# Drain of the attention pipeline: last-head softmax masked after the exponential on VectorE, and the last pair slots and tail reordered on PE, ScalarE and VectorE

A Trainium2 kernel in raw Bass, reviewed for correctness before it was run.

## The reference

~~~python
import numpy as np
import jax
import jax.numpy as jnp
def _softmax(x, axis=-1):
    return jax.nn.softmax(x, axis=axis)
def _gelu(x):
    return jax.nn.gelu(x, approximate=True)
def _silu(x):
    return jax.nn.silu(x)
def _sigmoid(x):
    return jax.nn.sigmoid(x)
def _layernorm(x, axis=-1, eps=1e-05):
    m = jnp.mean(x, axis=axis, keepdims=True)
    v = jnp.var(x, axis=axis, keepdims=True)
    return (x - m) / jnp.sqrt(v + eps)
def _scatter_add(tgt, idx, src, axis=0):
    return tgt.at[idx].add(src)
def _segment_sum(src, seg, n):
    return jax.ops.segment_sum(src, seg, n)
kernel_name = 'mk_seq_preln_d1_jaxref_r8_e2c8a8'
def setup_inputs(seed: int=0):
    np.random.seed(seed)
    _w = jnp.asarray
    def _L0_attn_setup():
        import jax, jax.numpy as jnp
        import numpy as np
        B, N, DIM = (4, 128, 128)
        H, DH, ORDER = (16, 64, 3)
        MAXREL = 64
        INNER = H * DH
        VOCAB = 2 * MAXREL + 1
        SCALE = DH ** (-0.5)
        TOPK = int(0.25 * N)
        key = jax.random.key(seed)
        ks = jax.random.split(key, 8)
        s = 0.02
        return {'x': jax.random.normal(ks[0], (B, N, DIM), jnp.float32), 'Wqkv': jax.random.normal(ks[1], (3 * INNER, DIM), jnp.float32) * s, 'bqkv': jnp.zeros((3 * INNER,), jnp.float32), 'Wout': jax.random.normal(ks[2], (DIM, INNER), jnp.float32) * s, 'bout': jnp.zeros((DIM,), jnp.float32), 'rel_k_emb': jax.random.normal(ks[3], (VOCAB, DH), jnp.float32) * s, 'rel_v_emb': jax.random.normal(ks[4], (VOCAB, DH), jnp.float32) * s, 'alphas_raw': jax.random.normal(ks[5], (ORDER, H), jnp.float32) * 0.5}
    _L0_attn_in = _L0_attn_setup()
    def _L0_ffn_setup():
        import jax, jax.numpy as jnp
        import numpy as np
        B, S, IN, OUT, E, R = (8, 512, 128, 128, 8, 8)
        LORA_ALPHA = 16
        SCALING = LORA_ALPHA / R
        key = jax.random.key(seed)
        k = jax.random.split(key, 6)
        x = jax.random.normal(k[0], (B, S, IN), dtype=jnp.float32)
        base_w = jax.random.normal(k[1], (OUT, IN), dtype=jnp.float32) * 0.02
        base_b = jnp.zeros((OUT,), dtype=jnp.float32)
        lora_A = jax.random.normal(k[2], (IN, R), dtype=jnp.float32) * 0.02
        lora_B = jax.random.normal(k[3], (E, R, OUT), dtype=jnp.float32) * 0.02
        router_w = jax.random.normal(k[4], (E, IN), dtype=jnp.float32) * 0.02
        router_b = jnp.zeros((E,), dtype=jnp.float32)
        return {'x': x, 'base_w': base_w, 'base_b': base_b, 'lora_A': lora_A, 'lora_B': lora_B, 'router_w': router_w, 'router_b': router_b}
    _L0_ffn_in = _L0_ffn_setup()
    _d = {'L0_attn_x': _L0_attn_in['x'], 'L0_attn_Wqkv': _L0_attn_in['Wqkv'], 'L0_attn_bqkv': _L0_attn_in['bqkv'], 'L0_attn_Wout': _L0_attn_in['Wout'], 'L0_attn_bout': _L0_attn_in['bout'], 'L0_attn_rel_k_emb': _L0_attn_in['rel_k_emb'], 'L0_attn_rel_v_emb': _L0_attn_in['rel_v_emb'], 'L0_attn_alphas_raw': _L0_attn_in['alphas_raw'], 'L0_ffn_base_w': _L0_ffn_in['base_w'], 'L0_ffn_base_b': _L0_ffn_in['base_b'], 'L0_ffn_lora_A': _L0_ffn_in['lora_A'], 'L0_ffn_lora_B': _L0_ffn_in['lora_B'], 'L0_ffn_router_w': _L0_ffn_in['router_w'], 'L0_ffn_router_b': _L0_ffn_in['router_b']}
    _x0 = _d['L0_attn_x']
    _d['L0_attn_x'] = jax.random.normal(jax.random.fold_in(jax.random.key(seed), 1), (8, 256, 128), dtype=_x0.dtype)
    del _x0
    return _d
def reference(L0_attn_x, L0_attn_Wqkv, L0_attn_bqkv, L0_attn_Wout, L0_attn_bout, L0_attn_rel_k_emb, L0_attn_rel_v_emb, L0_attn_alphas_raw, L0_ffn_base_w, L0_ffn_base_b, L0_ffn_lora_A, L0_ffn_lora_B, L0_ffn_router_w, L0_ffn_router_b):
    def _L0_attn_ref(x, Wqkv, bqkv, Wout, bout, rel_k_emb, rel_v_emb, alphas_raw):
        import jax, jax.numpy as jnp
        import numpy as np
        B, N, DIM = (4, 128, 128)
        H, DH, ORDER = (16, 64, 3)
        MAXREL = 64
        INNER = H * DH
        VOCAB = 2 * MAXREL + 1
        SCALE = DH ** (-0.5)
        TOPK = int(0.25 * N)
        b, n, _ = x.shape
        qkv = x @ Wqkv.T + bqkv
        q, k, v = jnp.split(qkv, 3, axis=-1)
        to_heads = lambda t: t.reshape(b, n, H, DH).transpose(0, 2, 1, 3)
        q, k, v = (to_heads(q), to_heads(k), to_heads(v))
        scores = jnp.einsum('bhid,bhjd->bhij', q, k) * SCALE
        coords = jnp.arange(n)
        dist = jnp.clip(coords[:, None] - coords[None, :], -MAXREL, MAXREL) + MAXREL
        rel_k = rel_k_emb[dist]
        scores = scores + jnp.einsum('bhid,ijd->bhij', q, rel_k)
        top_vals = jax.lax.top_k(scores, TOPK)[0]
        threshold = top_vals[..., -1:]
        scores = jnp.where(scores < threshold, -jnp.inf, scores)
        attn = jax.nn.softmax(scores, axis=-1)
        rel_v = rel_v_emb[dist]
        alphas = jax.nn.sigmoid(alphas_raw)
        res = jnp.zeros_like(v)
        v_curr = v
        for i in range(ORDER):
            a_v = jnp.einsum('bhij,bhjd->bhid', attn, v_curr)
            if i == 0:
                a_v = a_v + jnp.einsum('bhij,ijd->bhid', attn, rel_v)
            v_curr = a_v
            res = res + alphas[i][None, :, None, None] * v_curr
        out = res.transpose(0, 2, 1, 3).reshape(b, n, INNER)
        return out @ Wout.T + bout
    def _L0_ffn_ref(x, base_w, base_b, lora_A, lora_B, router_w, router_b):
        import jax, jax.numpy as jnp
        import numpy as np
        B, S, IN, OUT, E, R = (8, 512, 128, 128, 8, 8)
        LORA_ALPHA = 16
        SCALING = LORA_ALPHA / R
        result = jnp.einsum('bsd,od->bso', x, base_w) + base_b
        logits = jnp.einsum('bsd,ed->bse', x, router_w) + router_b
        gating = jax.nn.softmax(logits, axis=-1).astype(jnp.bfloat16)
        mid = jnp.einsum('bsd,dr->bsr', x, lora_A)
        lora_out = jnp.einsum('bsr,erd,bse->bsd', mid, lora_B, gating.astype(jnp.float32))
        return result + lora_out * SCALING
    x = L0_attn_x
    x = x + _L0_attn_ref(_layernorm(x, axis=-1), L0_attn_Wqkv, L0_attn_bqkv, L0_attn_Wout, L0_attn_bout, L0_attn_rel_k_emb, L0_attn_rel_v_emb, L0_attn_alphas_raw)
    x = x + _L0_ffn_ref(_layernorm(x, axis=-1), L0_ffn_base_w, L0_ffn_base_b, L0_ffn_lora_A, L0_ffn_lora_B, L0_ffn_router_w, L0_ffn_router_b)
    return x
_drawn_inputs = setup_inputs
def setup_inputs(seed=0):
    import zlib
    import numpy as np
    out = dict(_drawn_inputs(seed))
    spreads = {'L0_attn_bqkv': (0.0, 0.1),
     'L0_attn_bout': (0.0, 0.1),
     'L0_ffn_base_b': (0.0, 0.1),
     'L0_ffn_router_b': (0.0, 0.8)}
    factors = {'L0_attn_rel_k_emb': 5.604,
     'L0_attn_rel_v_emb': 6.806,
     'L0_attn_alphas_raw': 3.668,
     'L0_ffn_lora_A': 6.4,
     'L0_ffn_lora_B': 6.238,
     'L0_ffn_router_w': 8.0}
    for name, (base, spread) in spreads.items():
        noise = np.random.default_rng([zlib.crc32(name.encode()), seed]).standard_normal(out[name].shape)
        drawn = base * np.exp(spread * noise) if base else spread * noise
        out[name] = jnp.asarray(drawn.astype(out[name].dtype))
    for name, factor in factors.items():
        out[name] = (out[name] * factor).astype(out[name].dtype)
    return out
~~~

## The kernel before

This version passed the check below.

Parts that the change does not touch are left out, as marked.

~~~python
import numpy as np
import concourse.bass as bass
from concourse import mybir
from contextlib import ExitStack
def preln_attention_ffn(nc: bass.Bass, x_d, wqkv_d, bqkv_d, wout_d, bout_d, relk_d, relv_d, relvc_d, alphas_d,
                        wffn_d, bffn_d, lorab_d, out_d):
    f32, bf16 = mybir.dt.float32, mybir.dt.bfloat16
    ALU, ACT = mybir.AluOpType, mybir.ActivationFunctionType
    AX = mybir.AxisListType
    B, N, DIM = x_d.shape
    P = 128
    VOCAB, DH = relv_d.shape
    MAXREL = (VOCAB - 1) // 2
    NP = wqkv_d.shape[1] // (3 * P)
    ORDER = alphas_d.shape[1] // NP
    TOPK = 32
    ROUNDS = TOPK // 8
    SCALE = DH ** -0.5
    E_ = 8
    R_ = lorab_d.shape[0] // E_
    SCALING = 16 / R_
    EPS = 1e-5
    T = N // P
    TILES = B * T
    PAIRS = B * NP
    HEADS = 2 * PAIRS
    LOW = -3.0e38
    PENALTY = 1.0e30
    STEEP = 2.0 ** 64
    WIN = 192
    FILL = MAXREL - 1
    DYN = P + FILL
    ROW = 2 * DYN + P
    LEFT = MAXREL
    AROW = 2 * WIN + 2 * MAXREL
    REST = E_ + R_
    FFN = DIM + REST
    DRING = 4
    band_d = [nc.dram_tensor(f"band_scratch{i}", (P, 2 * ROW), f32).ap() for i in range(2)]
    diag_d = [nc.dram_tensor(f"diag_scratch{i}", (P, AROW), f32).ap() for i in range(DRING)]
    ctx = ExitStack()
    with ctx:
        def sb(name, shape, dt=f32):
            return ctx.enter_context(nc.sbuf_tensor(name, shape, dt))
        def sem(name):
            return ctx.enter_context(nc.semaphore(name))
# ... lines 47 to 110 left out
        def pb(name):
            return ctx.enter_context(nc.psum_tensor(name, [P, 512], f32))
# ... lines 113 to 158 left out
        def reach(eng, semaphore, value):
            if value > 0:
                eng.wait_ge(semaphore, value)
        def ring(eng, semaphores, i):
            if i >= 0:
                eng.wait_ge(semaphores[i % len(semaphores)], 16 * (i // len(semaphores) + 1))
        SLOTS = range(-3, PAIRS + 4)
        MADE = 1 + 1 + 1 + 4 + 1 + 1 + 1 + 1 + 1
        INSIDE = B - 2
        DONE = TILES - T
        GROUPS = TILES // 4
        @block.sync
        def _(sp):
# ... lines 172 to 199 left out
            def send_a(g):
# ... lines 201 to 205 left out
                dst = bass.AP(diag_d[g % DRING].tensor, LEFT, [[AROW, P], [WIN, T], [1, WIN]])
                sp.dma_start(dst, src).then_inc(diag_out[g % DRING], 16)
            def fetch_diagonals(g):
                p = g // 2
# ... lines 210 to 246 left out
        def _(pool):
# ... lines 248 to 257 left out
            pool.wait_ge(made, 7)
            nc.gpsimd.tensor_scalar(mask[:, :, 1, :], mask[:, :, 1, :], -1.0, 1.0, ALU.mult, ALU.mult).then_inc(made, 1)
            nc.gpsimd.memset(bffn[:, DIM + E_:FFN], 0.0).then_inc(made, 1)
            nc.gpsimd.memset(warm[:], 1.0).then_inc(made, 1)
            nc.gpsimd.memset(halves[:], -0.5).then_inc(made, 1)
            nc.gpsimd.memset(eps[:], EPS).then_inc(made, 1)
            def add_skew(g):
# ... lines 265 to 267 left out
                near = bass.AP(s_sb[g % 4][:].tensor, 0, [[T * N, P], [N + MAXREL, T], [1, WIN]])
                nc.gpsimd.tensor_tensor(near, near, skew[p % 2][:, g % 2, :, :], ALU.add).then_inc(s_added, 1)
            def negative_max(g):
                pool.wait_ge(top_step, 14 * g + 2)
                reach(pool, exp_done, T * (g - 1))
                nc.gpsimd.tensor_scalar(nmax[g % 2][:], top8[g % 2][:, :, 0], -1.0, 1.0, ALU.mult,
                                        ALU.mult).then_inc(nmax_done, 1)
            def scale_limit(g):
                pool.wait_ge(top_step, 14 * (g + 1))
                reach(pool, ramp_done, T * (g - 1))
                nc.gpsimd.tensor_scalar(limit[g % 2][:], top8[g % 2][:, :, TOPK - 1], STEEP, 1.0, ALU.mult,
                                        ALU.mult).then_inc(limit_done, 1)
            def fill_band(p):
                pool.wait_ge(band_saved, 2 * (p + 1))
                edges = bass.AP(band[p % 2][:].tensor, FILL, [[2 * T * DYN, P], [T * DYN, 2], [2 * P - 1, 2], [0, FILL]])
                beyond = bass.AP(band[p % 2][:].tensor, 0, [[2 * T * DYN, P], [T * DYN, 2], [FILL + 2 * P, 2], [1, FILL]])
                nc.gpsimd.tensor_scalar(beyond, edges, 1.0, 1.0, ALU.mult, ALU.mult).then_inc(band_filled, 1)
            def add_penalty(g):
                pool.wait_ge(ramp_done, T * (g + 1))
                nc.gpsimd.tensor_tensor(s_sb[g % 4][:], s_sb[g % 4][:], pen[g % 2][:], ALU.subtract).then_inc(pen_added, 1)
            def normalise(g):
                pool.wait_ge(rinv_done, g + 1)
                for t in range(T):
                    nc.gpsimd.tensor_scalar(a_sb[g % 3][:, t, :], a_sb[g % 3][:, t, :], rinv[g % 2][:, t:t + 1], 1.0,
                                            ALU.mult, ALU.mult).then_inc(normed, 1)
            def clip_block(p):
                pool.wait_ge(t_saved, 2 * p + 2)
                reach(pool, r1_ready, 2 * (p - 1))
                src = bass.AP(aT[p % 4][:].tensor, MAXREL, [[2 * T * N, P], [T * N, 2], [N + MAXREL, T], [1, MAXREL]])
                nc.gpsimd.tensor_tensor(clip[p % 2][:], src, mask[:], ALU.mult).then_inc(clipped, 1)
            def scale_wout(hp, a, e):
                pool.wait_ge(alpha_done, 1)
                pool.wait_ge(wout_in, 16 * 2)
                for i in range(a, e):
                    nc.gpsimd.tensor_scalar(wk[:, i, hp, :], wout[:, hp, :], al[:, hp, i:i + 1], 1.0, ALU.mult,
                                            ALU.mult).then_inc(wk_done, 1)
            def second_variance(b):
                i = slice(T * b, T * (b + 1))
                pool.wait_ge(row_stats, 2 * TILES + 2 * T * (b + 1))
                nc.gpsimd.tensor_scalar(rstd[:, i], mv[:, i, 1], EPS, 1.0, ALU.add, ALU.mult).then_inc(var2_done, 1)
                nc.gpsimd.tensor_scalar(shift[:, i], mv[:, i, 0], -1.0, 1.0, ALU.mult, ALU.mult).then_inc(var2_done, 1)
            def second_scale(b):
                i = slice(T * b, T * (b + 1))
                pool.wait_ge(var2_done, 2 * (b + 1))
                nc.gpsimd.tensor_tensor(rstd[:, i], rstd[:, i], halves[:], ALU.pow).then_inc(rstd2_done, 1)
            def second_shift(b):
                i = slice(T * b, T * (b + 1))
                pool.wait_ge(rstd2_done, b + 1)
                nc.gpsimd.tensor_tensor(shift[:, i], shift[:, i], rstd[:, i], ALU.mult).then_inc(shift_done, 1)
            def second_normal(b, t):
                i = T * b + t
# ... lines 319 to 386 left out
            clip_block(q)
            pool.wait_ge(normed, T * HEADS)
            for i, (a, e) in enumerate(((0, T * INSIDE // 2), (T * INSIDE // 2, T * INSIDE), (T * INSIDE, DONE))):
                pool.wait_ge(f_saved, i + 1)
# ... lines 391 to 394 left out
        def _(act):
# ... lines 396 to 400 left out
            def save_xnT(g):
                act.wait_ge(xnT_ready, g + 1)
                nc.scalar.copy(xnT[:, g * 4 * P:(g + 1) * 4 * P], ps_y[:]).then_inc(xnT_saved, 1)
            def save_aT(g):
                p = g // 2
                act.wait_ge(t_ready, g + 1)
                reach(act, r3_ready, 2 * (p - 3))
                nc.scalar.copy(aT[p % 4][:, g % 2, :, :].rearrange("p c n -> p (c n)"), ps_a[:]).then_inc(t_saved, 1)
            def ramp(g):
                act.wait_ge(limit_done, g + 1)
                reach(act, pen_added, g - 1)
                for t in range(T):
                    nc.scalar.activation(pen[g % 2][:, t, :], s_sb[g % 4][:, t, :], ACT.Relu, bias=limit[g % 2][:, t:t + 1],
                                         scale=-STEEP).then_inc(ramp_done, 1)
            def exponent(g):
                act.wait_ge(pen_added, g + 1)
                act.wait_ge(nmax_done, g + 1)
                reach(act, t_ready, g - 2)
                ring(act, diag_out, g - 3)
                reach(act, rinv_done, g - 1)
                for t in range(T):
                    nc.scalar.activation(a_sb[g % 3][:, t, :], s_sb[g % 4][:, t, :], ACT.Exp, bias=nmax[g % 2][:, t:t + 1],
                                         scale=1.0, accum_out=rsum[g % 2][:, t:t + 1]).then_inc(exp_done, 1)
            def save_queries(p):
                hp = p % NP
                if p == 0:
                    act.wait_ge(q0_ready, 1)
                else:
                    act.wait_ge(qk_ready, p + 1)
                reach(act, s_ready, 2 * (p - 2))
                nc.scalar.activation(q_sb[p % 3][:], ps_qk[:, 0:N], ACT.Identity, bias=bqkv[:, hp, 0:1],
                                     scale=1.0).then_inc(qk_saved, 1)
                if p == 0:
                    act.wait_ge(qk_ready, 1)
                ps_k = ps_a[:, 0:N] if p == 0 else ps_qk[:, N:2 * N]
                nc.scalar.activation(k_sb[p % 3][:], ps_k, ACT.Identity, bias=kcol[:, hp:hp + 1],
                                     scale=SCALE).then_inc(qk_saved, 1)
            def save_band(p):
                for h in range(2):
                    ring(act, band_out, 2 * p + h - 4)
                    act.wait_ge(p_ready, 2 * p + h + 1)
                    nc.scalar.copy(band[p % 2][:, h, FILL:FILL + 2 * P], ps_p[h][:, 0:2 * P]).then_inc(band_saved, 1)
            def save_scores(p):
                for h in range(2):
                    act.wait_ge(s_ready, 2 * p + h + 1)
                    reach(act, exp_done, T * (2 * p + h - 3))
                    nc.scalar.copy(s_sb[(2 * p + h) % 4][:].rearrange("p t n -> p (t n)"), ps_s[h][:]).then_inc(s_saved, 1)
            def save_diagonals(p):
                act.wait_ge(g_ready, p + 1)
                reach(act, r1_ready, 2 * (p - 1))
                nc.scalar.copy(diagT[p % 2][:].rearrange("p h t n -> p (h t n)"), ps_d[:]).then_inc(g_saved, 1)
            def save_values(p):
                act.wait_ge(v_ready, p + 1)
                reach(act, r1_ready, 2 * (p - 1))
                nc.scalar.copy(v_sb[p % 2][:].rearrange("p t d -> p (t d)"), ps_v[:, 0:N]).then_inc(v_saved, 1)
            def save_first(p, r1):
                hp = p % NP
                act.wait_ge(r1_ready, 2 * p + 2)
                reach(act, proj_done, p - 2)
                for t in range(T):
                    nc.scalar.activation(r1T[p % 3][:, t * P:(t + 1) * P], r1[:, t * P:(t + 1) * P], ACT.Identity,
                                         bias=rcol[:, hp, t:t + 1], scale=1.0).then_inc(r1_saved, 1)
            def save_second(p):
                act.wait_ge(r2_ready, 2 * p + 2)
                reach(act, proj_done, p - 1)
                nc.scalar.copy(r2T[p % 2][:], ps_r2[:, 0:N]).then_inc(r2_saved, 1)
            def save_third(p):
                act.wait_ge(r3_ready, 2 * p + 2)
                reach(act, proj_done, p - 1)
                nc.scalar.copy(r3T[p % 2][:], ps_r3[:, 0:N]).then_inc(r3_saved, 1)
            def save_rows(q):
                i = q - 2
                a, e = (0 if on(q - 2) else 1), (2 if on(q - 3) else 1)
# ... lines 474 to 488 left out
            def second_steps(q):
                b = q // NP - 2
                if 0 <= b < INSIDE and q % NP == 1:
                    save_ynT(b)
                if 0 <= b < INSIDE and q % NP in (2, 3):
                    save_layer(b, q % NP - 2)
            def save_projection(b):
                act.wait_ge(proj_done, NP * (b + 1))
                reach(act, y_done, b)
                nc.scalar.copy(yp_sb[:].rearrange("p t d -> p (t d)"), ps_y[:, 0:T * DIM]).then_inc(yp_saved, 1)
            def slot(q):
                if on(q - 1):
                    ramp(2 * q - 1)
                if on(q + 3):
                    save_queries(q + 3)
                if on(q + 2):
                    save_band(q + 2)
                late = not on(q + 3)
                if late:
                    save_diagonals(q - 2)
                if on(q - 1):
                    exponent(2 * q - 1)
                    save_aT(2 * q - 2)
                if on(q - 2) and not late:
                    save_diagonals(q - 2)
                if on(q + 1):
                    save_scores(q + 1)
                if on(q):
                    ramp(2 * q)
                if on(q - 3):
                    save_second(q - 3)
                if on(q - 4):
                    save_third(q - 4)
                if on(q - 2):
                    save_first(q - 2, ps_r1)
                second_steps(q)
                if late:
                    save_aT(2 * q - 1)
                    save_values(q - 1)
                if on(q):
                    exponent(2 * q)
                if on(q - 1) and not late:
                    save_aT(2 * q - 1)
                    save_values(q - 1)
                if on(q - 2):
                    save_rows(q)
                if q >= NP + 3 and q % NP == 3:
                    save_projection(q // NP - 1)
            def gate_weights(i, a, e):
                act.wait_ge(lmax_done, i + 1)
                nc.scalar.activation(gate[:, a:e, :], gate[:, a:e, :], ACT.Exp).then_inc(gate_exp, 1)
            def save_zT(i, a, e):
                act.wait_ge(zT_ready, i + 1)
                nc.scalar.mul(zT[:, a:e, :].rearrange("p b n -> p (b n)"), ps_z[i][:, 0:(e - a) * P],
# ... lines 543 to 545 left out
            save_queries(0)
            act.wait_ge(var_done, 2)
            nc.scalar.activation(std[:, 4:TILES], mv[:, 4:TILES, 1], ACT.Sqrt).then_inc(std_done, 1)
            for q in (-2, -1):
                save_band(q + 2)
                if on(q + 1):
                    save_scores(q + 1)
                save_queries(q + 3)
            act.wait_ge(late_in, 16 * 8)
            nc.scalar.activation(al[:], al[:], ACT.Exp, scale=-1.0).then_inc(alpha_exp, 1)
            act.wait_ge(relv_done, 2 * T + 1)
            for q in range(0, PAIRS):
                slot(q)
                if 0 <= q < GROUPS - 1:
                    save_xnT(q + 1)
            save_values(PAIRS - 1)
            save_ynT(INSIDE)
            q = PAIRS
            save_diagonals(q - 2)
            save_aT(2 * q - 2)
            exponent(2 * q - 1)
            save_second(q - 3)
            save_third(q - 4)
            save_first(q - 2, ps_r1)
            save_rows(q)
            save_aT(2 * q - 1)
            save_second(q - 2)
            gate_weights(0, 0, DONE)
            nc.scalar.activation(warm[:, 0:1], warm[:, 0:1], ACT.Sqrt).then_inc(warmed, 1)
            save_third(q - 3)
            act.wait_ge(r3_ready, 2 * (q - 3))
            save_rows_of(1, (q - 1) % 2, q)
            save_third(q - 2)
            save_diagonals(q - 1)
            save_first(q - 1, ps_s1)
            act.wait_ge(r2_ready, 2 * (q - 2))
            save_rows_of(0, (q - 1) % 2, q + 1)
            save_zT(0, 0, 4)
            save_second(q - 1)
            act.wait_ge(r3_ready, 2 * (q - 2))
            save_rows_of(1, q % 2, q + 2)
            save_zT(1, 4, B - 1)
            save_third(q - 1)
            act.wait_ge(row_stats, 4 * TILES)
            nc.scalar.activation(std[:, DONE:TILES], mv[:, DONE:TILES, 1], ACT.Sqrt, bias=eps[:, 0:1]).then_inc(last_root, 1)
            act.wait_ge(warmed, 1)
            nc.scalar.activation(warm[:, 0:1], warm[:, 0:1], ACT.Exp).then_inc(warmed, 1)
            act.wait_ge(last_f, 2 * T)
            nc.scalar.copy(ffn[:, DONE:TILES, 0:DIM], ps_p0[:, 0:T * DIM].rearrange("p (t c) -> p t c", t=T)
                           ).then_inc(last_f_saved, 1)
            gate_weights(1, DONE, TILES)
            save_zT(2, B - 1, B)
        @block.vector
        def _(dve):
            steps = [0]
            def own(ins):
                steps[0] += 1
                ins.then_inc(dve_p, 1)
# ... lines 604 to 614 left out
            def normal_rows(a, e):
                own(nc.vector.reciprocal(rstd[:, a:e], std[:, a:e]))
                for i in range(a, e):
                    nc.vector.tensor_scalar(xn[:, i, :], x_sb[:, i, :], mv[:, i, 0:1], rstd[:, i:i + 1],
                                            ALU.subtract, ALU.mult).then_inc(xn_done, 1)
            moments(0, 4)
            dve.wait_ge(std_done, 1)
            normal_rows(0, 4)
            dve.wait_ge(relk_in, 32)
            own(nc.vector.tensor_scalar(relkt[:, 0, :], relk[:, 0:P], relk[:, P:VOCAB], None, ALU.subtract))
            nc.vector.tensor_scalar(relkt[:, 1, :], relk[:, 1:VOCAB], relk[:, 0:1], None, ALU.subtract).then_inc(relk_done, 1)
            dve.wait_ge(cols_in, 16)
            nc.vector.tensor_scalar(kcol[:], bqkv[:, :, 1], SCALE, None, ALU.mult).then_inc(cols_done, 1)
            moments(4, TILES)
            dve.wait_ge(std_done, 2)
            normal_rows(4, TILES)
            dve.wait_ge(late_in, 16 * 8)
            for t in range(T):
                nc.vector.tensor_scalar(rcol[:, :, t], bqkv[:, :, 2], relvc[:, t:t + 1], None, ALU.add).then_inc(relv_done, 1)
                nc.vector.tensor_tensor(relv[:, t, :], relv[:, t, :], edge[:, t, :], ALU.subtract).then_inc(relv_done, 1)
            nc.vector.tensor_tensor(clipv[:], edge[:, 1, :], edge[:, 0, :], ALU.subtract).then_inc(relv_done, 1)
            STEPS = T * (2 * ROUNDS - 1)
            def divide(g):
                dve.wait_ge(exp_done, T * (g + 1))
                reach(dve, normed, T * (g - 1))
                nc.vector.reciprocal(rinv[g % 2][:], rsum[g % 2][:]).then_inc(rinv_done, 1)
            def top(g):
                m, s = top8[g % 2], s_sb[g % 4]
                step = STEPS * g
                dve.wait_ge(s_added, g + 1)
                reach(dve, nmax_done, g - 1)
                reach(dve, limit_done, g - 1)
                for n in range(ROUNDS):
# ... lines 648 to 653 left out
                    if n < ROUNDS - 1:
                        for t in range(T):
# ... lines 656 to 659 left out
                            step += 1
                    if n == 2 and g > 0:
                        divide(g - 1)
            def add_projection(b):
                i = slice(T * b, T * (b + 1))
                dve.wait_ge(proj_done, NP * (b + 1))
                nc.vector.tensor_tensor(y_sb[:, i, :], ps_y[:, 0:T * DIM].rearrange("p (t c) -> p t c", t=T), y_sb[:, i, :],
                                        ALU.add).then_inc(y_done, 1)
            def row_moments(b):
                n = 2 * TILES + 2 * T * b
                dve.wait_ge(y_done, b + 1)
                for t in range(T):
                    nc.vector.bn_stats(stats[:, T * b + t, :], y_sb[:, T * b + t, :]).then_inc(row_stats, 1)
                for t in range(T):
                    dve.wait_ge(row_stats, n + t + 1)
                    nc.vector.bn_aggr(mv[:, T * b + t, :], stats[:, T * b + t, :]).then_inc(row_stats, 1)
            def mask_last(g):
                dve.wait_ge(top_step, STEPS * (g + 1))
                dve.wait_ge(pen_added, g - 1)
                for t in range(T):
                    own(nc.vector.tensor_scalar(pen[g % 2][:, t, :], s_sb[g % 4][:, t, :], top8[g % 2][:, t, TOPK - 1:TOPK],
                                                PENALTY, ALU.is_lt, ALU.mult))
                nc.vector.tensor_tensor(s_sb[g % 4][:], s_sb[g % 4][:], pen[g % 2][:], ALU.subtract).then_inc(pen_added, 1)
            def normalise_last(g):
                dve.wait_ge(rinv_done, g + 1)
                for t in range(T):
                    nc.vector.tensor_scalar(a_sb[g % 3][:, t, :], a_sb[g % 3][:, t, :], rinv[g % 2][:, t:t + 1], None,
                                            ALU.mult).then_inc(normed, 1)
            def add_bias(a, e):
                dve.wait_ge(layer_saved, e)
                nc.vector.tensor_tensor(ffn[:, a:e, 0:DIM + E_], ffn[:, a:e, 0:DIM + E_],
                                        bffn[:, 0:DIM + E_].unsqueeze(1).to_broadcast([P, e - a, DIM + E_]), ALU.add
                                        ).then_inc(f_saved, 1)
            def add_layer_bias(a, e):
                dve.wait_ge(f_ready, 1)
                nc.vector.tensor_tensor(ffn[:, a:e, :], ps_s0[:, 0:T * FFN].rearrange("p (t c) -> p t c", t=T),
                                        bffn[:].unsqueeze(1).to_broadcast([P, T, FFN]), ALU.add).then_inc(f_saved, 1)
            def gate_logits(a, e, logits):
                own(nc.vector.tensor_reduce(lmax[:, a:e], logits, AX.X, ALU.max))
                nc.vector.tensor_tensor(gate[:, a:e, :], logits, lmax[:, a:e].unsqueeze(2).to_broadcast([P, e - a, E_]),
                                        ALU.subtract).then_inc(lmax_done, 1)
            def low_rank(i, a, e, middle):
                n = e - a
                dve.wait_ge(gate_exp, i + 1)
                own(nc.vector.tensor_reduce(gsum[:, a:e], gate[:, a:e, :], AX.X, ALU.add))
                own(nc.vector.reciprocal(ginv[:, a:e], gsum[:, a:e]))
                own(nc.vector.tensor_tensor(gbf[:, a:e, :], gate[:, a:e, :],
                                            ginv[:, a:e].unsqueeze(2).to_broadcast([P, n, E_]), ALU.mult))
                nc.vector.tensor_tensor(z_sb[:, a:e, :, :], gbf[:, a:e, :].unsqueeze(3).to_broadcast([P, n, E_, R_]),
                                        middle.unsqueeze(2).to_broadcast([P, n, E_, R_]), ALU.mult).then_inc(z_done, 1)
            def send_rows(i, a, e, tiles=range(T)):
                dve.wait_ge(by_done, (2, 3, 4)[i])
                for t in tiles:
                    dve.wait_ge(l_ready, T * i + t + 1)
                    nc.vector.tensor_tensor(o_sb[:, T * a + t:T * e:T, :],
                                            ps_l[T * i + t][:, 0:(e - a) * DIM].rearrange("p (i d) -> p i d", d=DIM),
                                            y_sb[:, T * a + t:T * e:T, :], ALU.add).then_inc(o_done, 1)
            for g in range(HEADS):
                top(g)
                if g == 0:
                    dve.wait_ge(alpha_exp, 1)
                    own(nc.vector.tensor_scalar(al[:], al[:], 1.0, None, ALU.add))
                    nc.vector.reciprocal(al[:], al[:]).then_inc(alpha_done, 1)
                q = g // 2
                if g % 2 == 1 and q >= NP + 4 and q % NP == 4:
                    row_moments(q // NP - 1)
            mask_last(HEADS - 1)
            dve.wait_ge(ffn_in, 64)
            add_bias(0, T * INSIDE // 2)
            divide(HEADS - 1)
            normalise_last(HEADS - 1)
            add_bias(T * INSIDE // 2, T * INSIDE)
            add_layer_bias(T * INSIDE, DONE)
            dve.wait_ge(f_saved, 3)
            gate_logits(0, DONE, ffn[:, 0:DONE, DIM:DIM + E_])
            low_rank(0, 0, DONE, ffn[:, 0:DONE, DIM + E_:FFN])
            add_projection(B - 1)
            row_moments(B - 1)
            dve.wait_ge(last_root, 1)
            own(nc.vector.reciprocal(rstd[:, DONE:TILES], std[:, DONE:TILES]))
            for i in range(DONE, TILES):
                nc.vector.tensor_scalar(yn[:, i, :], y_sb[:, i, :], mv[:, i, 0:1], rstd[:, i:i + 1],
                                        ALU.subtract, ALU.mult).then_inc(last_yn, 1)
            dve.wait_ge(ynT_ready, B)
            nc.vector.tensor_copy(ynT[:, DONE * P:TILES * P], ps_y[:, 0:T * P]).then_inc(last_ynT, 1)
            send_rows(0, 0, 4, (0,))
# ... lines 746 to 753 left out
        def _(pe):
            mm, transpose = nc.tensor.matmul, nc.tensor.transpose
            def normal_columns(g):
# ... lines 757 to 760 left out
                last.then_inc(xnT_ready, 1)
            def attention_columns(g):
                pe.wait_ge(normed, T * (g + 1))
                reach(pe, t_saved, g)
                for c in range(T):
                    for t in range(T):
                        last = transpose(ps_a[:, c * N + t * P:c * N + (t + 1) * P],
                                         a_sb[g % 3][:, t, c * P:(c + 1) * P], ident[:])
                last.then_inc(t_ready, 1)
            def queries_and_keys(p):
                b, hp = divmod(p, NP)
# ... lines 772 to 782 left out
                mm(ps_k, wqkv[:, hp, P:2 * P], xnT[:, b * N:(b + 1) * N], start=True,
                   stop=True).then_inc(qk_ready, 1)
            def values(p):
                b, hp = divmod(p, NP)
                pe.wait_ge(qk_saved, 2 * past(p + 4))
# ... lines 788 to 805 left out
            def scores(p):
                pe.wait_ge(qk_saved, 2 * p + 2)
                reach(pe, s_saved, 2 * p)
                for t in range(T):
                    for h in range(2):
# ... lines 811 to 813 left out
                        if t == T - 1:
                            last.then_inc(s_ready, 1)
            def diagonal_columns(p):
                for g in (2 * p, 2 * p + 1):
                    ring(pe, diag_in, g)
# ... lines 819 to 823 left out
            def value_part(p, r1):
                pe.wait_ge(v_saved, p + 1)
                pe.wait_ge(t_saved, 2 * p + 2)
                for c in range(T):
                    for h in range(2):
                        d = slice(h * DH, (h + 1) * DH)
                        mm(r1[d, 0:N], v_sb[p % 2][:, c, d], aT[p % 4][:, h, c, :], start=(c == 0), stop=False)
            def relative_part(p, r1):
                pe.wait_ge(g_saved, p + 1)
                pe.wait_ge(clipped, p + 1)
# ... lines 834 to 837 left out
                for h in range(2):
                    d = slice(h * DH, (h + 1) * DH)
                    mm(r1[d, MAXREL:MAXREL + P], clipv[:], clip[p % 2][:, h, :, :].rearrange("p t n -> p (t n)"),
                       start=False, stop=True).then_inc(r1_ready, 1)
            def first_power(p):
                pe.wait_ge(g_saved, p + 1)
                value_part(p, ps_r1)
                relative_part(p, ps_r1)
            def next_power(ps, r, i, p, ready):
                for c in range(T):
                    for h in range(2):
                        d = slice(h * DH, (h + 1) * DH)
                        last = mm(ps[d, 0:N], r[:, i, c, d], aT[p % 4][:, h, c, :], start=(c == 0), stop=(c == T - 1))
                        if c == T - 1:
                            last.then_inc(ready, 1)
            def project(p, parts=range(ORDER)):
                b, hp = divmod(p, NP)
                pe.wait_ge(wk_done, ORDER * min(p + 1, NP))
                for i in parts:
# ... lines 857 to 870 left out
                    if i == ORDER - 1:
                        last.then_inc(proj_done, 1)
            def second_power(p):
                pe.wait_ge(rows_saved, p + 1 if p < PAIRS - 1 else p + 2)
                pe.wait_ge(band_saved, 2 * past(p + 5))
                reach(pe, r2_saved, p)
                next_power(ps_r2, rows[p % 2], 0, p, r2_ready)
            def third_power(p):
                pe.wait_ge(rows_saved, p + 2 if p < PAIRS - 1 else p + 3)
                pe.wait_ge(band_saved, 2 * past(p + 6))
                reach(pe, r3_saved, p)
                next_power(ps_r3, rows[(p + 1) % 2], 1, p, r3_ready)
            def powers_back(q):
                pe.wait_ge(r1_saved, 2 * past(q - 2))
                reach(pe, r2_saved, q - 2)
# ... lines 886 to 906 left out
                mm(ps_p1[:, N:N + FFN], ynT[:, i * P:(i + 1) * P], wffn[:], start=True, stop=True).then_inc(layer_ready, 1)
            def second_steps(q):
                b = q // NP - 2
                if 0 <= b < INSIDE and q % NP == 1:
                    second_columns(b)
                if 0 <= b < INSIDE and q % NP in (2, 3):
                    layer(b, q % NP - 2)
            def slot(q):
                second_steps(q)
                if on(q + 3):
                    queries_and_keys(q + 3)
                if on(q + 2):
                    relative_keys(q + 2)
                if on(q + 1):
                    scores(q + 1)
                late = not on(q + 3)
                if late:
                    diagonal_columns(q - 2)
                if on(q - 1):
                    attention_columns(2 * q - 2)
                if on(q - 2) and not late:
                    diagonal_columns(q - 2)
                if on(q - 3):
                    second_power(q - 3)
                if on(q - 4):
                    third_power(q - 4)
                if on(q - 2):
                    first_power(q - 2)
                if on(q - 1):
                    attention_columns(2 * q - 1)
                    values(q - 1)
                if on(q - 4):
                    project(q - 4)
                if on(q - 2):
                    powers_back(q)
            def middle_columns(i, a, e):
                pe.wait_ge(z_done, 1 if e < B else 2)
                pe.wait_ge((v_saved, t_saved, rows_saved)[i], (PAIRS, HEADS, PAIRS + 2)[i])
                for b in range(a, e):
                    last = transpose(ps_z[i][:, (b - a) * P:(b - a + 1) * P],
                                     z_sb[:, T * b:T * (b + 1), :, :].rearrange("p t e r -> p (t e r)"), ident[:])
                last.then_inc(zT_ready, 1)
            def experts(i, a, e):
                pe.wait_ge(zT_saved, i + 1)
# ... lines 951 to 960 left out
            for q in (-2, -1):
                relative_keys(q + 2)
                if on(q + 1):
                    scores(q + 1)
                queries_and_keys(q + 3)
            pe.wait_ge(relv_done, 2 * T + 1)
            for q in range(0, PAIRS):
                slot(q)
                if 0 <= q < GROUPS - 1:
                    normal_columns(q + 1)
            q = PAIRS
            values(q - 1)
            second_columns(INSIDE)
            diagonal_columns(q - 2)
            attention_columns(2 * q - 2)
            second_power(q - 3)
            pe.wait_ge(ynT_saved, INSIDE + 1)
            for t in range(T):
                i = T * INSIDE + t
                last = mm(ps_s0[:, t * FFN:(t + 1) * FFN], ynT[:, i * P:(i + 1) * P], wffn[:], start=True, stop=True)
            last.then_inc(f_ready, 1)
            third_power(q - 4)
            first_power(q - 2)
            project(q - 4)
            powers_back(q)
            attention_columns(2 * q - 1)
            second_power(q - 2)
            third_power(q - 3)
            pe.wait_ge(s_saved, HEADS)
            value_part(q - 1, ps_s1)
            pe.wait_ge(rows_saved, q - 1)
            pe.wait_ge(r2_saved, q - 1)
            power_back(1, r2T[(q - 2) % 2])
            project(q - 3)
            third_power(q - 2)
            diagonal_columns(q - 1)
            project(q - 2, (0, 1))
            relative_part(q - 1, ps_s1)
            project(q - 2, (2,))
            pe.wait_ge(r1_saved, 2 * q)
            power_back(0, r1T[(q - 1) % 3])
            middle_columns(0, 0, 4)
            second_power(q - 1)
            middle_columns(1, 4, B - 1)
            pe.wait_ge(r2_saved, q)
            power_back(1, r2T[(q - 1) % 2])
            project(q - 1, (0,))
            third_power(q - 1)
            project(q - 1, (1, 2))
            pe.wait_ge(f_saved, 3)
            experts(0, 0, 4)
            experts(1, 4, B - 1)
            pe.wait_ge(r3_saved, q)
            pe.wait_ge(r2_saved, q)
            for t in range(T):
                mm(ps_p1[:, t * REST:(t + 1) * REST], ident[:], bffn[:, DIM:FFN], start=(t == 0), stop=False)
            for t in range(T):
                mm(ps_p0[:, t * DIM:(t + 1) * DIM], ident[:], bffn[:, 0:DIM], start=(t == 0), stop=False)
            pe.wait_ge(last_yn, T)
            pe.wait_ge(y_done, B)
            for t in range(T):
                last = transpose(ps_y[:, t * P:(t + 1) * P], yn[:, DONE + t, :], ident[:])
            last.then_inc(ynT_ready, 1)
            pe.wait_ge(last_ynT, 1)
# ... lines 1025 to 1034 left out
def kernel(L0_attn_x, L0_attn_Wqkv, L0_attn_bqkv, L0_attn_Wout, L0_attn_bout, L0_attn_rel_k_emb,
# ... lines 1036 to 1063 left out
    for name, a in ins.items():
        a = np.ascontiguousarray(a)
        arrays[f"in_{name}"] = a
        args.append(nc.dram_tensor(f"in_{name}", a.shape, mybir.dt.from_np(a.dtype), kind="ExternalInput").ap())
    args.append(nc.dram_tensor("out_0", f["x"].shape, mybir.dt.float32, kind="ExternalOutput").ap())
# ... lines 1069 to 1072 left out
~~~

## The change

The change shortens the end of the pipeline. For the last head, ScalarE takes the exponential of the unmasked scores while top-k is still running. VectorE then zeroes entries below the threshold and forms the row sum in one `scalar_tensor_tensor`, replacing the penalty pass. The last two pair slots and the tail are re-interleaved so that second and third powers, diagonals and some of the projections start earlier.

~~~diff
--- before.py
+++ after.py
@@ -24,9 +24,8 @@
     TILES = B * T
     PAIRS = B * NP
     HEADS = 2 * PAIRS
     LOW = -3.0e38
-    PENALTY = 1.0e30
     STEEP = 2.0 ** 64
     WIN = 192
     FILL = MAXREL - 1
     DYN = P + FILL
@@ -420,8 +419,16 @@
                 reach(act, rinv_done, g - 1)
                 for t in range(T):
                     nc.scalar.activation(a_sb[g % 3][:, t, :], s_sb[g % 4][:, t, :], ACT.Exp, bias=nmax[g % 2][:, t:t + 1],
                                          scale=1.0, accum_out=rsum[g % 2][:, t:t + 1]).then_inc(exp_done, 1)
+            def last_exponent(g):
+                act.wait_ge(s_added, g + 1)
+                act.wait_ge(nmax_done, g + 1)
+                act.wait_ge(t_ready, g - 2)
+                ring(act, diag_out, g - 3)
+                for t in range(T):
+                    nc.scalar.activation(a_sb[g % 3][:, t, :], s_sb[g % 4][:, t, :], ACT.Exp, bias=nmax[g % 2][:, t:t + 1],
+                                         scale=1.0).then_inc(exp_done, 1)
             def save_queries(p):
                 hp = p % NP
                 if p == 0:
                     act.wait_ge(q0_ready, 1)
@@ -502,9 +509,9 @@
                 if on(q + 3):
                     save_queries(q + 3)
                 if on(q + 2):
                     save_band(q + 2)
-                late = not on(q + 3)
+                late, tight = not on(q + 3), not on(q + 2)
                 if late:
                     save_diagonals(q - 2)
                 if on(q - 1):
                     exponent(2 * q - 1)
@@ -512,8 +519,22 @@
                 if on(q - 2) and not late:
                     save_diagonals(q - 2)
                 if on(q + 1):
                     save_scores(q + 1)
+                if tight:
+                    if q < PAIRS - 1:
+                        save_second(q - 3)
+                        save_third(q - 4)
+                    save_first(q - 2, ps_r1)
+                    ramp(2 * q)
+                    save_rows(q)
+                    save_aT(2 * q - 1)
+                    save_values(q - 1)
+                    exponent(2 * q)
+                    if q < PAIRS - 1:
+                        save_second(q - 2)
+                        save_third(q - 3)
+                    return
                 if on(q):
                     ramp(2 * q)
                 if on(q - 3):
                     save_second(q - 3)
@@ -557,36 +578,36 @@
             for q in range(0, PAIRS):
                 slot(q)
                 if 0 <= q < GROUPS - 1:
                     save_xnT(q + 1)
+            last_exponent(2 * PAIRS - 1)
             save_values(PAIRS - 1)
             save_ynT(INSIDE)
             q = PAIRS
             save_diagonals(q - 2)
             save_aT(2 * q - 2)
-            exponent(2 * q - 1)
             save_second(q - 3)
             save_third(q - 4)
             save_first(q - 2, ps_r1)
+            save_aT(2 * q - 1)
             save_rows(q)
-            save_aT(2 * q - 1)
-            save_second(q - 2)
             gate_weights(0, 0, DONE)
             nc.scalar.activation(warm[:, 0:1], warm[:, 0:1], ACT.Sqrt).then_inc(warmed, 1)
+            save_second(q - 2)
             save_third(q - 3)
             act.wait_ge(r3_ready, 2 * (q - 3))
             save_rows_of(1, (q - 1) % 2, q)
-            save_third(q - 2)
             save_diagonals(q - 1)
             save_first(q - 1, ps_s1)
+            save_third(q - 2)
             act.wait_ge(r2_ready, 2 * (q - 2))
             save_rows_of(0, (q - 1) % 2, q + 1)
-            save_zT(0, 0, 4)
             save_second(q - 1)
             act.wait_ge(r3_ready, 2 * (q - 2))
             save_rows_of(1, q % 2, q + 2)
+            save_zT(0, 0, 4)
+            save_third(q - 1)
             save_zT(1, 4, B - 1)
-            save_third(q - 1)
             act.wait_ge(row_stats, 4 * TILES)
             nc.scalar.activation(std[:, DONE:TILES], mv[:, DONE:TILES, 1], ACT.Sqrt, bias=eps[:, 0:1]).then_inc(last_root, 1)
             act.wait_ge(warmed, 1)
             nc.scalar.activation(warm[:, 0:1], warm[:, 0:1], ACT.Exp).then_inc(warmed, 1)
@@ -674,13 +695,13 @@
                     dve.wait_ge(row_stats, n + t + 1)
                     nc.vector.bn_aggr(mv[:, T * b + t, :], stats[:, T * b + t, :]).then_inc(row_stats, 1)
             def mask_last(g):
                 dve.wait_ge(top_step, STEPS * (g + 1))
-                dve.wait_ge(pen_added, g - 1)
-                for t in range(T):
-                    own(nc.vector.tensor_scalar(pen[g % 2][:, t, :], s_sb[g % 4][:, t, :], top8[g % 2][:, t, TOPK - 1:TOPK],
-                                                PENALTY, ALU.is_lt, ALU.mult))
-                nc.vector.tensor_tensor(s_sb[g % 4][:], s_sb[g % 4][:], pen[g % 2][:], ALU.subtract).then_inc(pen_added, 1)
+                dve.wait_ge(exp_done, T * (g + 1))
+                for t in range(T):
+                    own(nc.vector.scalar_tensor_tensor(a_sb[g % 3][:, t, :], s_sb[g % 4][:, t, :],
+                                                       top8[g % 2][:, t, TOPK - 1:TOPK], a_sb[g % 3][:, t, :], ALU.is_ge,
+                                                       ALU.mult, accum_out=rsum[g % 2][:, t:t + 1]))
             def normalise_last(g):
                 dve.wait_ge(rinv_done, g + 1)
                 for t in range(T):
                     nc.vector.tensor_scalar(a_sb[g % 3][:, t, :], a_sb[g % 3][:, t, :], rinv[g % 2][:, t:t + 1], None,
@@ -723,12 +744,12 @@
                 q = g // 2
                 if g % 2 == 1 and q >= NP + 4 and q % NP == 4:
                     row_moments(q // NP - 1)
             mask_last(HEADS - 1)
+            divide(HEADS - 1)
+            normalise_last(HEADS - 1)
             dve.wait_ge(ffn_in, 64)
             add_bias(0, T * INSIDE // 2)
-            divide(HEADS - 1)
-            normalise_last(HEADS - 1)
             add_bias(T * INSIDE // 2, T * INSIDE)
             add_layer_bias(T * INSIDE, DONE)
             dve.wait_ge(f_saved, 3)
             gate_logits(0, DONE, ffn[:, 0:DONE, DIM:DIM + E_])
@@ -918,21 +939,29 @@
                 if on(q + 2):
                     relative_keys(q + 2)
                 if on(q + 1):
                     scores(q + 1)
-                late = not on(q + 3)
+                late, tight = not on(q + 3), not on(q + 2)
                 if late:
                     diagonal_columns(q - 2)
                 if on(q - 1):
                     attention_columns(2 * q - 2)
                 if on(q - 2) and not late:
                     diagonal_columns(q - 2)
-                if on(q - 3):
+                if on(q - 3) and q < PAIRS - 1:
                     second_power(q - 3)
-                if on(q - 4):
+                if on(q - 4) and q < PAIRS - 1:
                     third_power(q - 4)
                 if on(q - 2):
                     first_power(q - 2)
+                if tight:
+                    project(q - 4)
+                    powers_back(q)
+                    attention_columns(2 * q - 1)
+                    values(q - 1)
+                    second_power(q - 2)
+                    third_power(q - 3)
+                    return
                 if on(q - 1):
                     attention_columns(2 * q - 1)
                     values(q - 1)
                 if on(q - 4):
@@ -972,41 +1001,40 @@
             values(q - 1)
             second_columns(INSIDE)
             diagonal_columns(q - 2)
             attention_columns(2 * q - 2)
-            second_power(q - 3)
+            first_power(q - 2)
+            attention_columns(2 * q - 1)
             pe.wait_ge(ynT_saved, INSIDE + 1)
             for t in range(T):
                 i = T * INSIDE + t
                 last = mm(ps_s0[:, t * FFN:(t + 1) * FFN], ynT[:, i * P:(i + 1) * P], wffn[:], start=True, stop=True)
             last.then_inc(f_ready, 1)
-            third_power(q - 4)
-            first_power(q - 2)
+            powers_back(q)
             project(q - 4)
-            powers_back(q)
-            attention_columns(2 * q - 1)
             second_power(q - 2)
             third_power(q - 3)
             pe.wait_ge(s_saved, HEADS)
             value_part(q - 1, ps_s1)
             pe.wait_ge(rows_saved, q - 1)
             pe.wait_ge(r2_saved, q - 1)
             power_back(1, r2T[(q - 2) % 2])
-            project(q - 3)
+            project(q - 3, (0, 1))
+            diagonal_columns(q - 1)
+            project(q - 3, (2,))
+            relative_part(q - 1, ps_s1)
             third_power(q - 2)
-            diagonal_columns(q - 1)
-            project(q - 2, (0, 1))
-            relative_part(q - 1, ps_s1)
-            project(q - 2, (2,))
             pe.wait_ge(r1_saved, 2 * q)
             power_back(0, r1T[(q - 1) % 3])
+            project(q - 2, (0, 1))
+            second_power(q - 1)
             middle_columns(0, 0, 4)
-            second_power(q - 1)
-            middle_columns(1, 4, B - 1)
             pe.wait_ge(r2_saved, q)
             power_back(1, r2T[(q - 1) % 2])
+            project(q - 2, (2,))
             project(q - 1, (0,))
             third_power(q - 1)
+            middle_columns(1, 4, B - 1)
             project(q - 1, (1, 2))
             pe.wait_ge(f_saved, 3)
             experts(0, 0, 4)
             experts(1, 4, B - 1)
~~~

## The check

The check is the build for the chip, then a run in the instruction-level simulator with its race detector on. The run must end, and the outputs must be finite and agree with the reference within bounds. The ways it can end:

A. it passes
B. a data race: two accesses to the same memory (SBUF, PSUM or DRAM) that nothing orders, a PSUM bank conflict among them
C. a semaphore race: a wait that different increments can meet, or an increment or clear that is not ordered with a wait and can change what the wait sees
D. deadlock or hang: instructions wait on each other for ever, whether the build finds the cycle, the simulator stops, or the run times out
E. NaN or inf turns up in an output or on the way
F. wrong values: finite, but they differ from the reference by more than the check allows
G. a read of memory that was never written or still holds another tile's data, or an access out of bounds
H. the build refuses the kernel: no space, an operand or instruction that the hardware rules do not allow, or a check of the builder such as low-precision accumulation
I. the chip stops the program with an error

## The review, before the run

Constants: T=2, NP=8, PAIRS=64, HEADS=128, STEPS=14. `tight` covers slots 62 and 63.

**Coverage after the reorder.**
- PE `second_power`: 59 and 60 in slot 62, 61 in slot 63, 62 and 63 in the tail.
- PE `third_power`: 58 and 59, then 60, then 61 to 63.
- `project` runs 58 to 63, each part once. The ScalarE saves match these lists.
- The early `return` skips `second_steps` and `save_projection`. Neither fires there, because 62%8=6 and 63%8=7.

**Waits and reuse, safe.**
- `save_second(60)` needs `proj_done` 59, and `project(58)` precedes `second_power(60)` on PE.
- `second_power(60)` needs `rows_saved` 61, given by `save_rows(62)`.
- `save_first(63)` needs `proj_done` 61, and `project(60)` is earlier.
- `save_second(63)` needs 62, given by both parts of `project(61)`.
- `third_power(63)` needs `rows_saved` 66, and `save_rows_of(1, q % 2, q + 2)` precedes `save_third(63)`.
- `save_aT(126)` needs `r3_ready` 120, met in slot 62.

**Last head, data.**
- `a_sb[1]` was last used by head 124. `t_ready` 125 and the `diag_out` ring at 124 free it.
- `last_exponent` does not write `rsum`, so dropping the `rinv_done` wait is sound.
- `mask_last` waits for `exp_done` 256, and `own` keeps `rsum` before `divide`.
- `is_ge` keeps ties, as the reference does.
- Dropping the VectorE increment of `pen_added` leaves no shown wait for 128.
- `accum_out` on `scalar_tensor_tensor` must exist and add. That is a small build or value risk.

**Deadlock.** In tight slots, `ramp(2*q)` now follows `save_first(q-2)`, which needs `clip_block(q-2)`. This hangs only if GpSimd queues that clip behind `add_penalty(2*q)`. Its inputs are ready a slot earlier, so that order is unlikely.

**PSUM.** `first_power` waits for `g_saved`, and `ps_z[2]` waits for `rows_saved`. Together they suggest that `ps_d`, `ps_r1` and the power-back output share a bank. The old tail ran `third_power(62)`, which waits for `rows_saved` 64, before `diagonal_columns(63)`. Now the diagonals come first, after only `project(61, (0, 1))`. If the guard inside `diagonal_columns` is the generic `rows_saved` p=63, PE writes while `save_rows_of(1, 1, 64)` reads. The Trainium skill's PSUM page counts any such access to one bank and quadrant as a collision. A special case for p=63 would close this.

**Least trusted: `normed`.** It has two producers. GpSimd `normalise` supplies counts up to 254 (heads 0 to 126). VectorE `normalise_last(127)` adds two.

PE `attention_columns(126)` waits for `normed` 254. That means head 126 only if VectorE's increments cannot arrive first.

Before the change they could not. `exponent(127)` stood after `save_aT(126)`, which needs `t_ready` 127, so PE had already passed the 254 wait. VectorE then waited for `exp_done` 256.

Now `last_exponent` runs before `save_aT(126)`. It waits only for `s_added` 128, `nmax_done` 128, `t_ready` 125 and the DMA of head 124. `divide(127)` reaches only `normed` T*126=252, and `normalise_last` waits only for its own `rinv_done`. Thus 252 from GpSimd plus 2 from VectorE can meet 254 while head 126 in `a_sb[0]` is still being scaled.

One path could still order them: GpSimd issuing `normalise(126)` before `negative_max(127)`, carried through `nmax_done`. But `negative_max` waits for `14 * g + 2`, after the first round, while `rinv` for head 126 appears after the third round (`n == 2`). That favours the maximum being queued first. No `dve.wait_ge(normed, T * g)` was added.

Chances: A 0.32, B 0.18, C 0.34, D 0.07, E 0.01, F 0.02, G 0.01, H 0.04, I 0.01.

Forecast: C

## The result

The version failed with a semaphore race.

~~~text
SemaphoreRace: DVE (I-12210) increments semaphore 150:normed from 254 to 255 and is not ordered after SP (I-1531)'s wait for it >= 254, which can be met by Pool (I-3803) (incremented it to 253), Pool (I-3804) (incremented it to 254) and also by Pool (I-3803) (incremented it to 253) and this update: on hardware the wait may pass after either.
~~~

## The repair

A later version passed the same check. Against the failing version:

~~~diff
--- before.py
+++ after.py
@@ -697,18 +697,19 @@
             def mask_last(g):
                 dve.wait_ge(top_step, STEPS * (g + 1))
                 dve.wait_ge(exp_done, T * (g + 1))
                 for t in range(T):
                     own(nc.vector.scalar_tensor_tensor(a_sb[g % 3][:, t, :], s_sb[g % 4][:, t, :],
                                                        top8[g % 2][:, t, TOPK - 1:TOPK], a_sb[g % 3][:, t, :], ALU.is_ge,
                                                        ALU.mult, accum_out=rsum[g % 2][:, t:t + 1]))
             def normalise_last(g):
                 dve.wait_ge(rinv_done, g + 1)
+                dve.wait_ge(normed, T * g)
                 for t in range(T):
                     nc.vector.tensor_scalar(a_sb[g % 3][:, t, :], a_sb[g % 3][:, t, :], rinv[g % 2][:, t:t + 1], None,
                                             ALU.mult).then_inc(normed, 1)
             def add_bias(a, e):
                 dve.wait_ge(layer_saved, e)
                 nc.vector.tensor_tensor(ffn[:, a:e, 0:DIM + E_], ffn[:, a:e, 0:DIM + E_],
                                         bffn[:, 0:DIM + E_].unsqueeze(1).to_broadcast([P, e - a, DIM + E_]), ALU.add
                                         ).then_inc(f_saved, 1)
             def add_layer_bias(a, e):
~~~

## Why

**Counts.** T is 2 and HEADS is 128. GpSimd's `normalise(g)` adds T to `normed` for each of heads 0 to 126, which makes 2 × 127 = 254. VectorE's `normalise_last(127)` adds the last two.

Heads 0 to 125 account for 252. The Pool increments to 253 and 254 in the message are therefore the two trips of `normalise(126)`. The VectorE increment from 254 to 255 is the first trip of `normalise_last(127)`. A wait for 254 means "head 126 is scaled", as in `pe.wait_ge(normed, T * (g + 1))` with g = 126. SP has a wait for the same value; the lines that hold it are left out.

**What ordered them before.** The old tail issued `exponent(2 * q - 1)` after `save_aT(2 * q - 2)`.
- `save_aT(126)` waits for `t_ready` 127.
- That increment comes from `attention_columns(126)`, after PE has passed `normed` 254.
- VectorE then needed `exp_done` 256 in `divide(127)`.

So both Pool increments came before VectorE added anything, and that version passed.

**What the change removed.** `last_exponent(2 * PAIRS - 1)` now runs ahead of `save_aT(126)`. It waits for `s_added` 128, `nmax_done` 128, `t_ready` 125 and the DMA of head 124. None of these requires that head 126 has been scaled.

VectorE continues through `mask_last(127)` on `exp_done` 256. Of `normed`, `divide(127)` asks only for `reach(dve, normed, T * (g - 1))`, which is 252. `normalise_last(127)` waits only for `rinv_done`, which VectorE itself raises.

VectorE can therefore increment while Pool stands at 252 or 253. The tool names one such sum: 253 from Pool plus one from VectorE meets 254. In the simulated run Pool came first, so the VectorE update is printed as 254 to 255. The detector objects because nothing forces that order.

Pool's call order is left out. Had `normalise(126)` stood ahead of `negative_max(127)`, the `nmax_done` wait in `last_exponent` would have carried the order. It cannot stand ahead of `add_skew(127)`: `top(127)` waits for `s_added` 128, and the `divide(126)` that `normalise(126)` needs runs inside `top(127)`. The report shows that nothing carried it.

**The repair.** It is one line in `normalise_last`: `dve.wait_ge(normed, T * g)`, that is 254. VectorE has added nothing at that point, so only Pool's 254 increments can meet the wait. Afterwards a wait for 254 on SP or PE cannot be met by a sum that includes VectorE's increments and omits one of Pool's.

This cures the fault rather than silencing the check: the count again stands for heads finished in order. It adds no cycle, since the repaired version runs to the end. The other lines of that hunk are unchanged context.

The early exponential, the masking in `scalar_tensor_tensor` and the PE and ScalarE reorder all stay, and the repaired version passes with them. The move of the last exponential ahead of `save_aT(126)` opened the race.

**Not settled.** Only one wait is reported. PE's wait for 254 is open by the same arithmetic, but no message names it. How likely the bad order is in time is not shown. Moving `last_exponent` back behind `save_aT(126)` should also restore the order (not run).

## On a chip

It could do harm: engines run independently and are ordered only by semaphores, as the Trainium skill's architecture overview states, and the message says the wait may pass after either update on hardware. PE's shown wait for 254 guards the transposes of `a_sb[g % 3]`, so an early pass could read rows of head 126 not yet multiplied by `rinv`, or being rewritten. What SP's wait guards is left out, no chip run is shown, and whether the timing ever occurs is unknown.

## The review in hindsight

The forecast was right, in letter and in cause. The deciding step was to treat `normed` as a counter with two producers and to ask what used to keep VectorE's two increments behind Pool's 254. Tracing the old path through `save_aT(126)` and `t_ready` 127 showed that the move of the last exponential removed it. Checking `divide(127)` showed a wait for only 252. The missing line it named, `dve.wait_ge(normed, T * g)`, is the repair word for word.

It placed the exposed wait on PE, where the tool names SP's wait for the same value, whose lines are left out. It also worked the sum as 252 plus 2, where the message gives 253 plus 1; both follow from the same gap.

The suspected bank conflict around `diagonal_columns(63)` was not borne out: the repaired version passes with that order unchanged. The same holds for the doubts about `accum_out` and about `ramp` in the tight slots.

## What to carry to other kernels

When two engines increment one semaphore, a wait for less than their combined total need not mean "these items are done" if the second producer can add before the first has reached the waited count. After moving work earlier, list every semaphore the moved chain later increments and find what used to hold it behind the other producer; that order may have come only through a long detour such as a transpose and its save. If the detour is gone, one repair is to have the second producer wait for the first one's total before it increments; check that this wait closes no cycle.
